# A change to a kernel

A Trainium2 kernel in Tile for eight cores. Each change is traced through the code before it is run; then its result is given, and at the end why.

## The inputs

From the reference program:

~~~python
kernel_name = 'mk_seq_postln_d1_jaxref_r8_02c4b4'
_drawn_inputs = setup_float32
def setup_float32(seed: int=0):
    np.random.seed(seed)
    _w = jnp.asarray
    def _L0_attn_setup():
        import jax, jax.numpy as jnp
        import numpy as np
        DIM = 128
        HEADS = 16
        DIM_HEAD = DIM // HEADS
        LATENT = DIM // 4
        SCALE = DIM_HEAD ** (-0.5)
        key = jax.random.key(0)
        ks = jax.random.split(key, 8)
        B, S = (2, 256)
        init = lambda k, shape, fan_in: jax.random.normal(k, shape, jnp.float32) * fan_in ** (-0.5)
        return {'x': jax.random.normal(ks[0], (B, S, DIM), jnp.float32), 'Wq': init(ks[1], (DIM, DIM), DIM), 'bq': jnp.zeros((DIM,), jnp.float32), 'Wl': init(ks[2], (DIM, LATENT), DIM), 'bl': jnp.zeros((LATENT,), jnp.float32), 'Wk': init(ks[3], (LATENT, DIM), LATENT), 'bk': jnp.zeros((DIM,), jnp.float32), 'Wv': init(ks[4], (LATENT, DIM), LATENT), 'bv': jnp.zeros((DIM,), jnp.float32), 'Wo': init(ks[5], (DIM, DIM), DIM), 'bo': jnp.zeros((DIM,), jnp.float32)}
    _L0_attn_in = _L0_attn_setup()
    def _L0_ffn_setup():
        import jax, jax.numpy as jnp
        import numpy as np
        B, L, H, E, FF, C = (4, 256, 128, 8, 512, 2)
        key = jax.random.key(0)
        ks = jax.random.split(key, 6)
        s = 0.02
        return {'x': jax.random.normal(ks[0], (B, L, H), dtype=jnp.float32), 'Wg': jax.random.normal(ks[1], (H, E), dtype=jnp.float32) * s, 'W1': jax.random.normal(ks[2], (E, H, FF), dtype=jnp.float32) * s, 'b1': jnp.zeros((E, FF), dtype=jnp.float32), 'W2': jax.random.normal(ks[3], (E, FF, H), dtype=jnp.float32) * s, 'b2': jnp.zeros((E, H), dtype=jnp.float32)}
    _L0_ffn_in = _L0_ffn_setup()
    _d = {'L0_attn_x': _L0_attn_in['x'], 'L0_attn_Wq': _L0_attn_in['Wq'], 'L0_attn_bq': _L0_attn_in['bq'], 'L0_attn_Wl': _L0_attn_in['Wl'], 'L0_attn_bl': _L0_attn_in['bl'], 'L0_attn_Wk': _L0_attn_in['Wk'], 'L0_attn_bk': _L0_attn_in['bk'], 'L0_attn_Wv': _L0_attn_in['Wv'], 'L0_attn_bv': _L0_attn_in['bv'], 'L0_attn_Wo': _L0_attn_in['Wo'], 'L0_attn_bo': _L0_attn_in['bo'], 'L0_ffn_Wg': _L0_ffn_in['Wg'], 'L0_ffn_W1': _L0_ffn_in['W1'], 'L0_ffn_b1': _L0_ffn_in['b1'], 'L0_ffn_W2': _L0_ffn_in['W2'], 'L0_ffn_b2': _L0_ffn_in['b2']}
    _x0 = _d['L0_attn_x']
    _d['L0_attn_x'] = jax.random.normal(jax.random.fold_in(jax.random.key(0), 1), (16, 256, 128), dtype=_x0.dtype)
    del _x0
    return _d
def setup_float32(seed=0):
    import zlib
    import numpy as np
    out = dict(_drawn_inputs(seed))
    spreads = {'L0_attn_bq': (0.0, 0.436),
     'L0_attn_bl': (0.0, 0.1),
     'L0_attn_bk': (0.0, 0.8),
     'L0_attn_bv': (0.0, 0.1),
     'L0_attn_bo': (0.0, 0.1),
     'L0_ffn_b1': (0.0, 0.427),
     'L0_ffn_b2': (0.0, 0.1)}
    factors = {}
    for name, (base, spread) in spreads.items():
        noise = np.random.default_rng([zlib.crc32(name.encode()), seed]).standard_normal(out[name].shape)
        drawn = base * np.exp(spread * noise) if base else spread * noise
        out[name] = jnp.asarray(drawn.astype(out[name].dtype))
    for name, factor in factors.items():
        out[name] = (out[name] * factor).astype(out[name].dtype)
    return out
def setup_inputs():
    return {k: jnp.asarray(v).astype(jnp.bfloat16) for k, v in setup_float32(0).items()}
~~~

## The kernel

This version passes the check below.

~~~python
import numpy as np
import ml_dtypes
import concourse.bass as bass
from concourse import mybir
from concourse.libnrt import CoreAddress, get_dma_mask_from_physical, logical_to_physical_core_id
BF16 = mybir.dt.bfloat16
FP16 = mybir.dt.float16
F32 = mybir.dt.float32
ALU = mybir.AluOpType
ACTF = mybir.ActivationFunctionType
AX = mybir.AxisListType
ET = mybir.EngineType
DIM = 128
NH = 16
DH = 8
LAT = 32
E = 8
FF = 512
K_SEL = 1024
EPS = 1e-5
SCALE = DH ** -0.5
NCAND = 16
SAFE = 72.0
NITER = 6
GROUPS = [list(range(8))]
def input_shard_spec():
    return {"L0_attn_x": (("core_a", "core_b", "hbm"), None, None)}
def _consts():
    p = np.arange(128)
    ident = np.eye(128, dtype=np.float32)
    heads = (p[:, None] // DH == p[None, :] // DH).astype(np.float32)
    cbf = heads.astype(ml_dtypes.bfloat16)
    cols = []
    c = p % NCAND
    offs = [2.0 * (c + 1) / 17.0 ** (i + 1) for i in range(NITER)] + [np.zeros(128)]
    cols.append(offs[0] - 1.0)
    for i in range(NITER):
        cols.append(offs[i + 1] - offs[i])
    for i in range(NITER):
        cols += [np.full(128, 2.0 / 17.0 ** (i + 1))] * NCAND
    cf = np.stack(cols, axis=1).astype(np.float32)
    cf = np.concatenate([cf, ident], axis=1).astype(np.float32)
    c16 = (p[:, None] % NCAND == np.arange(NCAND)[None, :]).astype(np.float16)
    return cbf, np.ascontiguousarray(cf), c16
def kernel(tc, ins, outs):
    nc = tc.nc
    out = outs[0]
    x_d = ins["L0_attn_x"]
    cbf_np, cf_np, c16_np = _consts()
    cbf_d = nc.inline_tensor(cbf_np, name="k_cbf")
    cf_d = nc.inline_tensor(cf_np, name="k_cf")
    c16_d = nc.inline_tensor(c16_np, name="k_c16")
    NCF = cf_np.shape[1]
    with tc.sbuf_pool(name="w", bufs=1) as wp, tc.sbuf_pool(name="work", bufs=4) as kp, \
            tc.psum_pool(name="small", bufs=1) as smp, tc.manual_schedule(engines={ET.PE, ET.Activation, ET.DVE, ET.Pool, ET.SP}):
        a2a_in = wp.tile([128, 512], F32, name="a2a_in")
        a2a_out = wp.tile([128, 512], F32, name="a2a_out")
        tau_all = wp.tile([128, 8, 1], F32, name="tau_all")
        o_mine = [wp.tile([128, 2, 128], BF16, name=f"o_mine{b}") for b in range(2)]
        o_all = [wp.tile([128, 8, 256], BF16, name=f"o_all{b}") for b in range(2)]
        with tc.collective(replica_groups=GROUPS, shared_outs=[a2a_out[:], tau_all[:], o_all[0][:], o_all[1][:]],
                           sems=5) as cc:
            s_tau, s_a2a, s_out = cc.sems[0], cc.sems[1:3], cc.sems[3:5]
            x_sb = wp.tile([128, 4, 128], BF16, name="x_sb")
            identt = wp.tile([128, 128], BF16, name="identt")
            ident = identt[:]
            heads = wp.tile([128, 128], BF16, name="heads")
            hm = wp.tile([128, NH], F32, name="hm")
            vmask = wp.tile([128, 4], F32, name="vmask")
            wl = wp.tile([128, 128], BF16, name="wl")
            wq = wp.tile([128, 128], BF16, name="wq")
            wk = wp.tile([128, 128], BF16, name="wk")
            wv = wp.tile([128, 128], BF16, name="wv")
            bl = wp.tile([128, 1], BF16, name="bl")
            bq = wp.tile([128, 1], BF16, name="bq")
            bo = wp.tile([128, 128], BF16, name="bo")
            wo = wp.tile([128, 128], BF16, name="wo")
            cf = wp.tile([128, NCF], F32, name="cf")
            m16 = wp.tile([128, NCAND], FP16, name="m16")
            wg = wp.tile([128, E], BF16, name="wg")
            wg0 = wp.tile([128, E], BF16, name="wg0")
            w1 = wp.tile([128, E, FF], BF16, name="w1")
            w10 = wp.tile([128, E, FF], BF16, name="w10")
            w2 = wp.tile([128, E, 4, 128], BF16, name="w2")
            b2z = wp.tile([128, 4, 128], BF16, name="b2z")
            dum = wp.tile([1, 8], F32, name="dum")
            onesb = wp.tile([128, 128], BF16, name="onesb")
            km = wp.tile([128, 2, 4, 256], BF16, name="km")
            nc.gpsimd.memset(identt[:], 0.0)
            nc.gpsimd.affine_select(out=identt[:], in_=identt[:], pattern=[[-1, 128]], compare_op=ALU.not_equal,
                                    fill=1.0, base=0, channel_multiplier=1)
            nc.vector.memset(onesb[:], 1.0)
            nc.vector.memset(dum[:], 0.0)
            nc.vector.memset(wl[:, LAT:128], 0.0)
            nc.vector.memset(bl[:], 0.0)
            nc.vector.memset(bl[LAT:LAT + 1, :], 1.0)
            nc.vector.memset(wk[:], 0.0)
            nc.vector.memset(wv[:], 0.0)
            nc.vector.memset(hm[:], 1.0)
            nc.vector.memset(km[:, 0], 0.0)
            def xload(eng, b):
                eng.dma_start(out=x_sb[:, 2 * b:2 * b + 2, :], in_=x_d[b].rearrange("(p i) d -> p i d", i=2))
            xload(nc.sync, 0)
            nc.scalar.dma_start(out=wl[:, 0:LAT], in_=ins["L0_attn_Wl"][:, :])
            nc.sync.dma_start(out=wq[:], in_=ins["L0_attn_Wq"][:, :])
            nc.scalar.dma_start(out=bl[0:LAT, :], in_=ins["L0_attn_bl"][:].unsqueeze(1))
            nc.sync.dma_start(out=wk[0:LAT, :], in_=ins["L0_attn_Wk"][:, :])
            nc.sync.dma_start(out=bq[:], in_=ins["L0_attn_bq"][:].unsqueeze(1))
            nc.gpsimd.dma_start(out=wk[LAT:LAT + 1, :], in_=ins["L0_attn_bk"][:].unsqueeze(0))
            xload(nc.sync, 1)
            nc.gpsimd.affine_select(out=hm[:], in_=hm[:], pattern=[[-DH, NH]], compare_op=ALU.is_ge,
                                    fill=0.0, base=0, channel_multiplier=1)
            nc.gpsimd.affine_select(out=hm[:], in_=hm[:], pattern=[[DH, NH]], compare_op=ALU.is_ge,
                                    fill=0.0, base=DH - 1, channel_multiplier=-1)
            nc.gpsimd.dma_start(out=wv[0:LAT, :], in_=ins["L0_attn_Wv"][:, :])
            nc.gpsimd.dma_start(out=wv[LAT:LAT + 1, :], in_=ins["L0_attn_bv"][:].unsqueeze(0))
            C0 = 0
            C1 = C0 + 1 + NITER
            C2 = C1 + NITER * NCAND
            identf = cf[:, C2:C2 + 128]
            nc.scalar.activation(dum[:], dum[:], ACTF.Exp)
            gbh = wp.tile([128, 128], BF16, name="gbh")
            gb = wp.tile([128, 4, E], F32, name="gb")
            mhalf = wp.tile([128, 4], F32, name="mhalf")
            half = wp.tile([128, 1], F32, name="half")
            latT = wp.tile([128, 512], BF16, name="latT")
            vaug = wp.tile([128, 4, NH, DH + 1], BF16, name="vaug")
            ht = wp.tile([128, 4, 128], BF16, name="ht")
            nc.vector.memset(vaug[:, :, :, DH:DH + 1], 1.0)
            nc.vector.memset(ht[:, :, 0:1], 1.0)
            nc.vector.memset(bo[:], 0.0)
            nc.vector.memset(gbh[:], 0.0)
            nc.gpsimd.memset(mhalf[:], -0.5)
            nc.gpsimd.memset(half[:], 0.5)
            nc.gpsimd.memset(km[:, 1], 0.0)
            nc.gpsimd.memset(b2z[:], 0.0)
            nc.gpsimd.memset(w10[0:1, :, :], 0.0)
            nc.sync.dma_start(out=wo[:], in_=ins["L0_attn_Wo"][:, :])
            nc.sync.dma_start(out=bo[0:1, :], in_=ins["L0_attn_bo"][:].unsqueeze(0))
            nc.sync.dma_start(out=cf[:], in_=cf_d[:, :])
            nc.sync.dma_start(out=heads[:], in_=cbf_d[:, :])
            nc.sync.dma_start(out=m16[:], in_=c16_d[:, :])
            nc.sync.dma_start(out=wg[:], in_=ins["L0_ffn_Wg"][:, :])
            nc.sync.dma_start(out=wg0[:], in_=ins["L0_ffn_Wg"][0:1, :].broadcast_to([128, E]))
            W1 = ins["L0_ffn_W1"]
            nc.sync.dma_start(out=w1[0:1, :, :], in_=ins["L0_ffn_b1"][:, :].unsqueeze(0))
            for g in range(2):
                es = slice(4 * g, 4 * g + 4)
                nc.sync.dma_start(out=w1[1:128, es, :], in_=W1[es, 1:128, :].rearrange("e h f -> h e f"))
                nc.sync.dma_start(out=w10[1:128, es, :],
                                  in_=W1[es, 0:1, :].rearrange("e h f -> h e f").broadcast_to([127, 4, FF]))
            for g in range(2):
                es = slice(4 * g, 4 * g + 4)
                nc.sync.dma_start(out=w2[:, es], in_=ins["L0_ffn_W2"][es].rearrange("e (c p) h -> p e c h", p=128))
            for t in range(4):
                nc.sync.dma_start(out=b2z[8 * t:8 * t + 8, t, :], in_=ins["L0_ffn_b2"][:, :])
            xT = wp.tile([128, 512], BF16, name="xT")
            qT = wp.tile([128, 512], BF16, name="qT")
            qm = wp.tile([128, 2, 4, 256], BF16, name="qm")
            h_sb = wp.tile([128, 4, 128], BF16, name="h_sb")
            hT = wp.tile([128, 4, 128], BF16, name="hT")
            def tok(b):
                return slice(b * 256, (b + 1) * 256)
            pools = {}
            def ps_pool(tag):
                return pools.get(tag, smp)
            def warm(n, tag):
                w_ps = ps_pool(tag).tile([128, 128], F32, name="w_ps", tag=tag)
                for _ in range(n):
                    nc.tensor.matmul(w_ps[:], lhsT=onesb[:], rhs=onesb[:], start=True, stop=True)
            def proj_x(b, tag):
                t_ps = smp.tile([128, 256], BF16, name="t_ps", tag=tag)
                for i in range(2):
                    nc.tensor.transpose(t_ps[:, i * 128:(i + 1) * 128], x_sb[:, 2 * b + i, :], ident)
                nc.vector.tensor_copy(xT[:, tok(b)], t_ps[:])
            def proj_lat(b, tag):
                lat_ps = smp.tile([128, 256], F32, name="lat_ps", tag=tag)
                nc.tensor.matmul(lat_ps[:], lhsT=wl[:], rhs=xT[:, tok(b)], start=True, stop=True)
                nc.vector.tensor_scalar(latT[:, tok(b)], lat_ps[:], bl[:], None, op0=ALU.add)
            def mul_q(b, dst):
                nc.tensor.matmul(dst, lhsT=wq[:], rhs=xT[:, tok(b)], start=True, stop=True)
            def proj_q(b, dst, eng):
                if eng is nc.scalar:
                    nc.scalar.activation(qT[:, tok(b)], dst, ACTF.Identity, bias=bq[:])
                else:
                    nc.vector.tensor_scalar(qT[:, tok(b)], dst, bq[:], None, op0=ALU.add)
            def proj_k(b, dst):
                nc.tensor.matmul(dst, lhsT=wk[:], rhs=latT[:, tok(b)], start=True, stop=True)
            def rows_k(b, src, r, eng):
                rows = slice(32 * r, 32 * r + 32)
                if eng is nc.scalar:
                    nc.scalar.copy(km[rows, b, r, :], src[rows, :])
                else:
                    nc.vector.tensor_copy(km[rows, b, r, :], src[rows, :])
            def mask_q(b, v):
                nc.vector.tensor_scalar(qm[:, b, v, :], qT[:, tok(b)], vmask[:, v:v + 1], None, op0=ALU.mult)
            def proj_v(b, tag):
                v_ps = smp.tile([128, 2, 128], F32, name="v_ps", tag=tag)
                for i in range(2):
                    t = 2 * b + i
                    nc.tensor.matmul(v_ps[:, i, :], lhsT=latT[:, t * 128:(t + 1) * 128], rhs=wv[:],
                                     start=True, stop=True)
                nc.vector.tensor_copy(vaug[:, 2 * b:2 * b + 2, :, 0:DH],
                                      v_ps[:].rearrange("p t (h d) -> p t h d", h=NH))
            UNITS = [(b, jb, rp, vp) for b in range(2) for rp in range(2) for vp in range(2) for jb in range(2)]
            s_tiles, p_tiles, pvs = {}, {}, {}
            def scores(g):
                b, jb, rp, vp = UNITS[g]
                s_ps = bigp.tile([128, 2, 2, 256], F32, name="s_ps", tag="bg")
                s_tiles[g] = s_ps
                for ri in range(2):
                    nc.tensor.matmul(s_ps[:, ri], lhsT=km[:, b, 2 * rp + ri, jb * 128:(jb + 1) * 128],
                                     rhs=qm[:, b, 2 * vp:2 * vp + 2, :], start=True, stop=True)
            def expo(g):
                pt = kp.tile([128, 2, 2, 256], BF16, name="pt")
                p_tiles[g] = pt
                nc.scalar.activation(pt[:], s_tiles.pop(g)[:], ACTF.Exp, scale=SCALE)
            def pvmul(g):
                b, jb, rp, vp = UNITS[g]
                blk = 2 * b + jb
                first = g % 8 == 0
                if first:
                    pvs[b] = smp.tile([128, 2, NH, DH + 1], F32, name="pv", tag="B" if b == 0 else "A")
                pv, pt = pvs[b], p_tiles.pop(g)
                for ri in range(2):
                    for vi in range(2):
                        h = 4 * (2 * rp + ri) + 2 * vp + vi
                        for ib in range(2):
                            nc.tensor.matmul(pv[:, ib, h, :], lhsT=pt[:, ri, vi, ib * 128:(ib + 1) * 128],
                                             rhs=vaug[:, blk, h, :], start=first, stop=(jb == 1),
                                             skip_group_check=True)
                            first = False
            ats, ys, mvs, rss, bnd_ps = {}, {}, {}, {}, {}
            at_all = wp.tile([128, 2, 2, 128], BF16, name="at_all")
            def att_norm(b, rp, n=1):
                pv, H2 = pvs[b], n * NH // 2
                hs = slice(rp * NH // 2, rp * NH // 2 + H2)
                rec = kp.tile([128, 2, H2], F32, name="rec")
                nc.vector.reciprocal(rec[:], pv[:, :, hs, DH])
                nc.vector.tensor_tensor(at_all[:, b].rearrange("p i (h d) -> p i h d", h=NH)[:, :, hs, :],
                                        pv[:, :, hs, 0:DH],
                                        rec[:].unsqueeze(3).broadcast_to([128, 2, H2, DH]), op=ALU.mult)
            def att_res(b, tag):
                yx = ps_pool(tag).tile([128, 272], F32, name="y_ps", tag=tag)
                bnd_ps[b] = yx
                y_ps = yx[:, 0:256].rearrange("p (i d) -> p i d", i=2)
                ys[b] = y_ps
                for i in range(2):
                    nc.tensor.matmul(y_ps[:, i, :], lhsT=ident, rhs=x_sb[:, 2 * b + i, :], start=(i == 0), stop=False,
                                     skip_group_check=True)
                    nc.tensor.matmul(y_ps[:, i, :], lhsT=onesb[:], rhs=bo[:], start=False, stop=False,
                                     skip_group_check=True)
            def att_T(b, tag):
                aT_ps = ps_pool(tag).tile([128, 2, 128], BF16, name="aT_ps", tag=tag)
                for i in range(2):
                    nc.tensor.transpose(aT_ps[:, i, :], at_all[:, b, i, :], ident)
                aT = kp.tile([128, 2, 128], BF16, name="aT")
                nc.vector.tensor_copy(aT[:], aT_ps[:])
                ats[b] = aT
            def att_out(b):
                aT = ats.pop(b)
                for i in range(2):
                    nc.tensor.matmul(ys[b][:, i, :], lhsT=aT[:, i, :], rhs=wo[:], start=False, stop=True,
                                     skip_group_check=True)
            def ln_stats(src, key):
                st = kp.tile([128, 2, 6], F32, name="st")
                mv = kp.tile([128, 2, 2], F32, name="mv")
                for i in range(2):
                    nc.vector.bn_stats(st[:, i, :], src[:, i, :])
                for i in range(2):
                    nc.vector.bn_aggr(mv[:, i, :], st[:, i, :])
                ve = kp.tile([128, 2], F32, name="ve")
                nc.vector.tensor_scalar(ve[:], mv[:, :, 1], EPS, None, op0=ALU.add)
                rs = kp.tile([128, 2], F32, name="rs")
                nc.gpsimd.tensor_tensor(rs[:], ve[:], mhalf[:, 0:2], op=ALU.pow)
                mvs[key], rss[key] = mv, rs
            def att_ht(b):
                for i in range(2):
                    nc.vector.tensor_scalar(ht[:, 2 * b + i, 1:128], ys[b][:, i, 1:128], mvs[b][:, i, 0:1],
                                            rss[b][:, i:i + 1], op0=ALU.subtract, op1=ALU.mult)
            def att_h(b):
                for i in range(2):
                    nc.vector.tensor_scalar(h_sb[:, 2 * b + i, :], ys[b][:, i, :], mvs[b][:, i, 0:1],
                                            rss[b][:, i:i + 1], op0=ALU.subtract, op1=ALU.mult)
            def ht_T(b, tag):
                hT_ps = ps_pool(tag).tile([128, 2, 128], BF16, name="hT_ps", tag=tag)
                for i in range(2):
                    nc.tensor.transpose(hT_ps[:, i, :], ht[:, 2 * b + i, :], ident)
                nc.vector.tensor_copy(hT[:, 2 * b:2 * b + 2, :], hT_ps[:])
            hTf = hT[:].rearrange("p t k -> p (t k)")
            def logits(b, tag):
                l_ps = ps_pool(tag).tile([128, 256], F32, name="l_ps", tag=tag)
                nc.tensor.matmul(l_ps[:], lhsT=wgr[:].rearrange("p e c -> p (e c)"), rhs=hTf[:, tok(b)],
                                 start=True, stop=True)
                nc.vector.tensor_copy(a2a_in[:, tok(b)], l_ps[:])
            lt = wp.tile([128, 4, E], F32, name="lt")
            lts = {}
            def logits_T(t):
                if t == 0:
                    lts[0] = smp.tile([128, 4, E], F32, name="lt_ps", tag="A")
                nc.tensor.matmul(lts[0][:, t, :], lhsT=a2a_in[:, t * 128:(t + 1) * 128],
                                 rhs=identf.rearrange("p (e c) -> p e c", c=NCAND)[:, :, 0],
                                 start=True, stop=True)
                if t == 3:
                    nc.vector.tensor_copy(lt[:], lts[0][:])
            wgp = wp.tile([128, E], BF16, name="wgp")
            wgr = wp.tile([128, E, NCAND], BF16, name="wgr")
            w1p = wp.tile([128, E, FF], BF16, name="w1p")
            sq = wp.tile([128, E], BF16, name="sq")
            bnd2 = wp.tile([128, 1], F32, name="bnd2")
            bnd = wp.tile([128, 1], F32, name="bnd")
            off = wp.tile([128, 1 + NITER], F32, name="off")
            stp = wp.tile([128, NITER, NCAND + 1], F32, name="stp")
            def prep_gate():
                nc.vector.tensor_sub(wgp[:], wg[:], wg0[:])
                nc.vector.tensor_copy(wgr[:], wgp[:].unsqueeze(2).broadcast_to([128, E, NCAND]))
                nc.vector.tensor_mul(sq[:], wg[:], wg[:])
            def prep_norm():
                nrm = bnd_ps[0][:, 264:264 + E]
                nc.tensor.matmul(nrm, lhsT=onesb[:], rhs=sq[:], start=False, stop=True, skip_group_check=True)
                nc.vector.tensor_reduce(bnd2[:], nrm, axis=AX.X, op=ALU.max)
                nc.vector.tensor_scalar(bnd2[:], bnd2[:], 128.0 * 1.05, 1e-12, op0=ALU.mult, op1=ALU.add)
                nc.gpsimd.tensor_tensor(bnd[:], bnd2[:], half[:], op=ALU.pow)
            def prep_steps():
                nc.vector.tensor_scalar(off[:], cf[:, C0:C1], bnd[:], None, op0=ALU.mult)
                nc.vector.tensor_scalar(stp[:, :, 0:NCAND], cf[:, C1:C2].rearrange("p (i c) -> p i c", c=NCAND),
                                        bnd[:], None, op0=ALU.mult)
            def prep_w1(e):
                nc.gpsimd.tensor_sub(w1p[:, e, :], w1[:, e, :], w10[:, e, :])
            FU = [(b, e) for b in range(2) for e in range(E)]
            u_tiles, h_tiles, y2s = {}, {}, {}
            ysb = wp.tile([128, E, 4, 128], BF16, name="ysb")
            def ffn1(f, half_):
                b, e = FU[f]
                if half_ == 0:
                    u_tiles[f] = fp.tile([128, 4, 256], F32, name="u_ps", tag="u")
                for c in (2 * half_, 2 * half_ + 1):
                    nc.tensor.matmul(u_tiles[f][:, c, :], lhsT=w1p[:, e, c * 128:(c + 1) * 128], rhs=hTf[:, tok(b)],
                                     start=True, stop=True)
            def gelu(f):
                hid = kp.tile([128, 4, 256], BF16, name="hid")
                h_tiles[f] = hid
                nc.scalar.activation(hid[:], u_tiles.pop(f)[:], ACTF.Gelu)
            def ffn2(f, i):
                b, e = FU[f]
                if i == 0:
                    y2s[f] = fp.tile([128, 2, 128], F32, name="y2", tag="y2")
                hid = h_tiles[f]
                for c in range(4):
                    nc.tensor.matmul(y2s[f][:, i, :], lhsT=hid[:, c, i * 128:(i + 1) * 128], rhs=w2[:, e, c, :],
                                     start=(c == 0), stop=(c == 3))
            def ffn_ev(f):
                b, e = FU[f]
                y2 = y2s.pop(f)
                if f in GATED:
                    for i in range(2):
                        nc.scalar.activation(ysb[:, e, 2 * b + i, :], y2[:, i, :], ACTF.Copy,
                                             scale=gb[:, 2 * b + i, e:e + 1])
                elif f % 4 == 3:
                    nc.scalar.copy(ysb[:, e, 2 * b:2 * b + 2, :], y2[:])
                else:
                    nc.vector.tensor_copy(ysb[:, e, 2 * b:2 * b + 2, :], y2[:])
            cmp = wp.tile([128, 512], FP16, name="cmp")
            srch = {"cand": off[:, 0:1]}
            def send_logits(b):
                inc = cc.remote_dma_broadcast_einops(a2a_out[:, tok(b)], a2a_in[:, tok(b)], remote_sem=s_a2a[b],
                                                     rearrange="R (S c) f -> S (R c) f")
                cc.wait_inc(s_a2a[b], inc, acquire=[a2a_out[:, tok(b)]])
            def search_init():
                n_ps = smp.tile([128, NCAND + 1], F32, name="n_ps", tag="B")
                nc.vector.memset(n_ps[:, NCAND:NCAND + 1], 1e9)
                srch["n"] = n_ps
            def search_first(b):
                if b == 0:
                    srch["cnt2"] = kp.tile([128, 2], FP16, name="cnt2")
                with nc.allow_low_precision(reason="counts up to 512 are exact in fp16"):
                    nc.vector.tensor_scalar(cmp[:, tok(b)], a2a_out[:, tok(b)], srch["cand"], 0.0, op0=ALU.is_ge,
                                            op1=ALU.add, accum_out=srch["cnt2"][:, b:b + 1])
                if b == 0:
                    nc.vector.tensor_add(stp[:, 0, NCAND:NCAND + 1], srch["cand"], off[:, 1:2])
            def search_count(it):
                cnt = kp.tile([128, 1], FP16, name="cnt")
                with nc.allow_low_precision(reason="counts up to 512 are exact in fp16"):
                    nc.vector.tensor_scalar(cmp[:], a2a_out[:], srch["cand"], 0.0, op0=ALU.is_ge, op1=ALU.add,
                                            accum_out=cnt[:])
                srch["cnt"] = cnt
                nc.vector.tensor_add(stp[:, it, NCAND:NCAND + 1], srch["cand"], off[:, it + 1:it + 2])
            def search_sum(it):
                parts = [srch["cnt2"][:, 0:1], srch["cnt2"][:, 1:2]] if it == 0 else [srch["cnt"][:]]
                for k, c in enumerate(parts):
                    nc.tensor.matmul(srch["n"][:, 0:NCAND], lhsT=c.broadcast_to([128, 128]), rhs=m16[:],
                                     start=(k == 0), stop=(k == len(parts) - 1))
            def search_update(it):
                ge = kp.tile([128, NCAND + 1], F32, name="ge")
                cand = kp.tile([128, 1], F32, name="cand")
                nc.vector.scalar_tensor_tensor(ge[:], srch["n"][:], float(K_SEL) - 0.5, stp[:, it, :],
                                               op0=ALU.is_ge, op1=ALU.mult, accum_out=cand[:])
                srch["cand"] = cand[:]
            def search_send():
                inc = cc.remote_dma_broadcast_einops(tau_all[:], srch["cand"], remote_sem=s_tau,
                                                     repeat="R p f -> S p R f")
                cc.wait_inc(s_tau, inc, acquire=[tau_all[:]])
            sg = wp.tile([128, 4, E], F32, name="sg")
            gT = wp.tile([128, 128], BF16, name="gT")
            zs = {}
            def gate_sig():
                nc.scalar.activation(sg[:], lt[:], ACTF.Tanh, scale=0.5)
                nc.vector.tensor_scalar(sg[:], sg[:], 0.5, 0.5, op0=ALU.mult, op1=ALU.add)
            def gates():
                gm = wp.tile([128, 4, E], F32, name="gm")
                nc.vector.tensor_tensor(gm[:], lt[:], tau_all[:].rearrange("p r f -> p (r f)").unsqueeze(1).broadcast_to([128, 4, E]), op=ALU.is_ge)
                nc.vector.tensor_tensor(gb[:], gm[:], sg[:], op=ALU.mult)
                nc.gpsimd.tensor_copy(gbh[:, 0:32].rearrange("p (t e) -> p t e", e=E), gb[:])
            def gates_T():
                gT_ps = smp.tile([128, 128], BF16, name="gT_ps", tag="A")
                nc.tensor.transpose(gT_ps[:], gbh[:], ident)
                nc.vector.tensor_copy(gT[:], gT_ps[:])
            dgs = {}
            def diag(t, e, eng):
                dg = dgp.tile([128, 128], BF16, name="dg", tag=f"dg{t}_{e}")
                dgs[t, e] = dg
                if eng == "v":
                    nc.vector.tensor_scalar(dg[:], ident, gb[:, t, e:e + 1], None, op0=ALU.mult)
                elif eng == "p":
                    nc.gpsimd.tensor_scalar(dg[:], ident, gb[:, t, e:e + 1], 1.0, op0=ALU.mult, op1=ALU.mult)
                else:
                    nc.scalar.activation(dg[:], ident, ACTF.Copy, scale=gb[:, t, e:e + 1])
            def comb_start(b, tag):
                z_ps = smp.tile([128, 2, 128], F32, name="z_ps", tag=tag)
                zs[b] = z_ps
                for i in range(2):
                    t = 2 * b + i
                    nc.tensor.matmul(z_ps[:, i, :], lhsT=ident, rhs=h_sb[:, t, :], start=(i == 0), stop=False,
                                     skip_group_check=True)
                    nc.tensor.matmul(z_ps[:, i, :], lhsT=gT[:], rhs=b2z[:, t, :], start=False, stop=False,
                                     skip_group_check=True)
            def comb(b, i, e, last):
                t = 2 * b + i
                lhsT = ident if 8 * b + e in GATED else dgs[t, e][:]
                nc.tensor.matmul(zs[b][:, i, :], lhsT=lhsT, rhs=ysb[:, e, t, :], start=False, stop=last,
                                 skip_group_check=True)
            nbs = {}
            def final_bias(b):
                nm = kp.tile([128, 2], F32, name="nm")
                nc.vector.tensor_scalar(nm[:], mvs[2 + b][:, :, 0], -1.0, None, op0=ALU.mult)
                nb = kp.tile([128, 2], F32, name="nb")
                nc.gpsimd.tensor_tensor(nb[:], nm[:], rss[2 + b][:], op=ALU.mult)
                nbs[b] = nb
            def final(b, i, on_act):
                z, mv, rs = zs[b], mvs[2 + b], rss[2 + b]
                if on_act:
                    nc.scalar.activation(o_mine[b][:, i, :], z[:, i, :], ACTF.Identity, scale=rs[:, i:i + 1],
                                         bias=nbs[b][:, i:i + 1])
                else:
                    nc.vector.tensor_scalar(o_mine[b][:, i, :], z[:, i, :], mv[:, i, 0:1], rs[:, i:i + 1],
                                            op0=ALU.subtract, op1=ALU.mult)
            def phys(arm, r):
                return logical_to_physical_core_id(arm.logical - arm.logical % 8 + r, arm.node_id_4)
            def deliver():
                ov = out[:, :, :].rearrange("(r b) (p i) d -> b p r (i d)", r=8, b=2, i=2)
                for arm in tc.SwitchCoreId([ET.Pool, ET.SP, ET.Activation], n=512):
                    me = arm.logical % 8
                    if me == 0:
                        for b in range(2):
                            nc.scalar.dma_start(out=ov[b][:, 0], in_=o_mine[b][:].rearrange("p t h -> p (t h)"))
                        for b in range(2):
                            inc = sum(get_dma_mask_from_physical(phys(arm, r), phys(arm, 0)).bit_count()
                                      for r in range(1, 8))
                            cc.wait_inc(s_out[b], inc, acquire=[o_all[b][:]])
                            nc.sync.dma_start(out=ov[b][:, 1:5], in_=o_all[b][:, 1:5])
                            nc.scalar.dma_start(out=ov[b][:, 5:8], in_=o_all[b][:, 5:8])
                    else:
                        to = CoreAddress.from_physical(phys(arm, 0))
                        for b in range(2):
                            cc.remote_dma(o_all[b][:, me, :], o_mine[b][:].rearrange("p t h -> p (t h)"),
                                          remote_sem=s_out[b], pid=to.pnc, routing_id=to.rid,
                                          dma_engine_mask=get_dma_mask_from_physical(phys(arm, me), phys(arm, 0)))
            mk = wp.tile([128, 2], F32, name="mk")
            flag = wp.tile([1, 1], mybir.dt.int32, name="flag")
            def k_max(b, src):
                nc.vector.tensor_reduce(mk[:, b:b + 1], src, axis=AX.X, op=ALU.max, apply_absolute_value=True)
            prod = wp.tile([128, 1], BF16, name="prod")
            overs = wp.tile([128, 1], BF16, name="overs")
            def bound_prod():
                mq = wp.tile([128, 1], F32, name="mq")
                nc.vector.tensor_reduce(mq[:], qT[:], axis=AX.X, op=ALU.max, apply_absolute_value=True)
                nc.vector.scalar_tensor_tensor(prod[:], mk[:, 0:1], mk[:, 1:2], mq[:], op0=ALU.max, op1=ALU.mult)
            def bound_heads():
                hs = bnd_ps[0][:, 256:257]
                nc.tensor.matmul(hs, lhsT=heads[:], rhs=prod[:], start=False, stop=True, skip_group_check=True)
                nc.vector.tensor_scalar(overs[:], hs, SAFE / SCALE, None, op0=ALU.is_gt)
            def bound_flag():
                n_over = bnd_ps[0][0:1, 258:259]
                nc.tensor.matmul(n_over, lhsT=overs[:], rhs=onesb[:, 0:1], start=False, stop=True,
                                 skip_group_check=True)
                nc.vector.tensor_copy(flag[:], n_over)
            def attention_max():
                with tc.For_i(0, 2, 1) as b, tc.For_i(0, 2, 1) as i, tc.For_i(0, 4, 1) as r:
                    s_ps = bigp.tile([128, 4, 256], F32, name="sx_ps", tag="bg")
                    for v in range(4):
                        nc.tensor.matmul(s_ps[:, v, :],
                                         lhsT=qm[:].rearrange("p b v t -> p (b v t)")[
                                             :, bass.ds(b * 1024 + i * 128 + v * 256, 128)],
                                         rhs=km[:].rearrange("p b r t -> p (b r t)")[
                                             :, bass.ds(b * 1024 + r * 256, 256)], start=True, stop=True)
                    nm = xp.tile([128, 4], F32, name="nm")
                    nc.vector.tensor_reduce(nm[:], s_ps[:], axis=AX.X, op=ALU.max)
                    nc.vector.tensor_scalar(nm[:], nm[:], -SCALE, None, op0=ALU.mult)
                    px = xp.tile([128, 4, 256], BF16, name="px")
                    for v in range(4):
                        nc.scalar.activation(px[:, v, :], s_ps[:, v, :], ACTF.Exp, scale=SCALE, bias=nm[:, v:v + 1])
                    t_ps = bigp.tile([128, 8, 128], BF16, name="tx_ps", tag="bg")
                    for k in range(8):
                        nc.tensor.transpose(t_ps[:, k, :], px[:, k // 2, (k % 2) * 128:(k % 2 + 1) * 128], ident)
                    pT = xp.tile([128, 8, 128], BF16, name="pT")
                    nc.vector.tensor_copy(pT[:], t_ps[:])
                    o_ps = bigp.tile([128, 4, DH + 1], F32, name="ox_ps", tag="bg")
                    D1 = DH + 1
                    for k in range(8):
                        nc.tensor.matmul(o_ps[:, k // 2, :], lhsT=pT[:, k, :],
                                         rhs=vaug[:].rearrange("p t h d -> p (t h d)")[
                                             :, bass.ds(b * (2 * NH * D1) + r * (4 * D1)
                                                        + ((k % 2) * NH + k // 2) * D1, D1)],
                                         start=(k % 2 == 0), stop=(k % 2 == 1))
                    nc.vector.tensor_copy(
                        pvs[1][:].rearrange("p i h d -> p (i h d)")[
                            :, bass.ds(i * (NH * D1) + r * (4 * D1), 4 * D1)].rearrange("p (h d) -> p h d", d=D1),
                        o_ps[:])
                    rx = xp.tile([128, 4], F32, name="rx")
                    nc.vector.reciprocal(rx[:], o_ps[:, :, DH])
                    nc.vector.tensor_tensor(
                        at_all[:].rearrange("p b i f -> p (b i f)")[
                            :, bass.ds(b * 256 + i * 128 + r * 32, 32)].rearrange("p (h d) -> p h d", d=DH),
                        o_ps[:, :, 0:DH], rx[:].unsqueeze(2).broadcast_to([128, 4, DH]), op=ALU.mult)
            with tc.psum_pool(name="big", bufs=3) as bigp:
                pools["bg"] = bigp
                warm(16, "B")
                proj_x(0, "A")
                q0 = bigp.tile([128, 256], F32, name="q0", tag="bg")
                k0 = bigp.tile([128, 256], F32, name="k0", tag="bg")
                warm(4, "B")
                proj_lat(0, "A")
                nc.vector.tensor_reduce(vmask[:], hm[:].rearrange("p (r v) -> p v r", v=4), axis=AX.X, op=ALU.add)
                mul_q(0, q0[:])
                proj_q(0, q0[:], nc.scalar)
                warm(4, "B")
                proj_k(0, k0[:])
                rows_k(0, k0, 0, nc.scalar)
                rows_k(0, k0, 1, nc.scalar)
                mask_q(0, 0)
                mask_q(0, 1)
                warm(7, "B")
                scores(0)
                scores(1)
                rows_k(0, k0, 2, nc.vector)
                rows_k(0, k0, 3, nc.vector)
                mask_q(0, 2)
                mask_q(0, 3)
                k_max(0, k0[:])
                proj_v(0, "A")
                proj_x(1, "B")
                qk1 = {}
                def side(g):
                    if g == 0:
                        proj_lat(1, "A")
                    elif g == 1:
                        t = smp.tile([128, 2, 256], F32, name="qk1", tag="A")
                        qk1["k"] = t[:, 1, :]
                        mul_q(1, t[:, 0, :])
                        proj_k(1, t[:, 1, :])
                        proj_q(1, t[:, 0, :], nc.vector)
                        for v in range(2):
                            mask_q(1, v)
                        for r in range(2):
                            rows_k(1, t[:, 1, :], r, nc.vector)
                    elif g == 2:
                        for r in range(2, 4):
                            rows_k(1, qk1["k"], r, nc.vector)
                        k_max(1, qk1["k"])
                        for v in range(2, 4):
                            mask_q(1, v)
                    elif g == 5:
                        proj_v(1, "A")
                        bound_prod()
                        prep_w1(0)
                        prep_w1(1)
                        prep_w1(2)
                    elif g == 6:
                        prep_gate()
                    elif g == 7:
                        att_norm(0, 0, 2)
                    elif g == 8:
                        att_T(0, "B")
                    elif g == 9:
                        att_res(0, "B")
                        att_out(0)
                        bound_heads()
                        ln_stats(ys[0], 0)
                    elif g == 10:
                        prep_norm()
                        bound_flag()
                        prep_w1(3)
                    elif g == 11:
                        att_norm(1, 0)
                        att_ht(0)
                        att_h(0)
                        prep_steps()
                        prep_w1(4)
                    elif g == 13:
                        warm(4, "bg")
                        ht_T(0, "B")
                    elif g == 14:
                        warm(4, "bg")
                    elif g == 15:
                        att_res(1, "B")
                        warm(5, "bg")
                for g in range(16):
                    expo(g)
                    if g + 2 < 16:
                        scores(g + 2)
                    pvmul(g)
                    side(g)
                    if g == 13:
                        over = nc.values_load(flag[:], engines=[ET.PE, ET.Activation, ET.DVE, ET.Pool, ET.SP])
                with tc.sbuf_pool(name="xp", bufs=2) as xp:
                    with tc.If(over != 0, preferred_fallthrough_block=False):
                        attention_max()
                        att_T(0, "bg")
                        att_res(0, "bg")
                        att_out(0)
                        ln_stats(ys[0], 0)
                        att_ht(0)
                        att_h(0)
                        ht_T(0, "bg")
            with tc.psum_pool(name="ffn", bufs=2, reuse_waits="tile") as fp, tc.sbuf_pool(name="dgp", bufs=1) as dgp:
                nc.scalar.activation(dum[:], dum[:], ACTF.Gelu)
                GATED = {13, 14, 15}
                ev = []
                def at(t, fn, *a):
                    ev.append((t, len(ev), fn, a))
                T0, TF = 2.65, 1.05
                at(-1, att_norm, 1, 1)
                at(0.8, att_T, 1, "A")
                at(0.9, ffn1, 0, 0)
                at(1.1, ffn1, 0, 1)
                at(1.5, att_out, 1)
                at(1.6, ffn1, 1, 0)
                at(1.8, ffn1, 1, 1)
                at(1.6, ln_stats, ys, 1)
                at(2.05, logits, 0, "A")
                at(3.0, send_logits, 0)
                at(3.3, att_ht, 1)
                at(4.3, ht_T, 1, "A")
                at(4.75, logits, 1, "A")
                at(5.4, send_logits, 1)
                at(5.45, search_first, 0)
                at(5.5, att_h, 1)
                at(6.2, search_init)
                at(2.1, prep_w1, 5)
                at(2.2, prep_w1, 6)
                at(2.3, prep_w1, 7)
                for t in range(4):
                    at(8.1 + 1.5 * t, logits_T, t)
                at(14.2, gate_sig)
                TS, TI = 7.4, 1.5
                at(TS, search_first, 1)
                for it in range(NITER):
                    if it:
                        at(TS + TI * it, search_count, it)
                    at(TS + TI * it + .74, search_sum, it)
                    at(TS + TI * it + 1.15, search_update, it)
                TE = TS + TI * NITER
                at(TE, search_send)
                TG = TE + 1.2
                at(TG, gates)
                for f in range(16):
                    base = T0 + TF * f
                    at(base - 1.0, gelu, f)
                    if f + 2 < 16:
                        at(base, ffn1, f + 2, 0)
                        at(base + .26, ffn1, f + 2, 1)
                    at(base + .53, ffn2, f, 0)
                    at(base + .79, ffn2, f, 1)
                    at(base + (1.4 if f % 4 == 3 or f in GATED else 1.1), ffn_ev, f)
                def diags(b, e0, e1, engs):
                    k = 0
                    for e in range(e0, e1):
                        if 8 * b + e in GATED:
                            continue
                        for i in range(2):
                            diag(2 * b + i, e, engs[k % len(engs)])
                            k += 1
                def combine(b, e0, e1):
                    for e in range(e0, e1):
                        for i in range(2):
                            comb(b, i, e, e == E - 1)
                at(TG + .4, gates_T)
                at(TG + .3, diags, 0, 0, 1, "v")
                at(TG + .41, diags, 0, 1, 8, "vpvpv")
                TC = T0 + TF * 15 + .6
                at(TC, comb_start, 0, "A")
                for e in range(8):
                    at(TC + .1 * e, combine, 0, e, e + 1)
                TZ = TC + 1
                at(TZ, ln_stats, zs, 0)
                at(TZ, final_bias, 0)
                at(TZ, comb_start, 1, "B")
                at(TZ, diags, 1, 0, 5, "vpva")
                for e in range(8):
                    at(TZ + .1 + .05 * e, combine, 1, e, e + 1)
                at(TZ + 1.5, final, 0, 0, True)
                at(TZ + 1.5, final, 0, 1, True)
                at(TZ + 1.2, ln_stats, zs, 1)
                at(TZ + 1.3, final_bias, 1)
                at(TZ + 2.3, final, 1, 0, False)
                at(TZ + 2.3, final, 1, 1, True)
                ev.sort(key=lambda q: (q[0], q[1]))
                for _, _, fn, a in ev:
                    if fn is ln_stats:
                        a = (a[0][a[1]], a[1] + (2 if a[0] is zs else 0))
                    fn(*a)
                deliver()
~~~

## The check

Each version is built for the chip and then run in the instruction-level simulator with its race detector on. The run must end, and the outputs must be finite and agree with the reference within bounds. A version can fail by a data race, a semaphore race, a deadlock, NaN or inf, wrong values, a read of memory that it has not written, or a refusal by the build. The simulator fills memory that was never written with NaN and refuses most reads of bytes that still belong to an earlier tile. Tile gives a tile its slot at its first write; tiles of one tag take their slots in the order in which the code first writes them, while other ready work may be reordered; a deadlock over slots is found when the kernel is built.

## Change 1, to the kernel above

~~~diff
--- before.py
+++ after.py
@@ -157,7 +157,6 @@
             xT = wp.tile([128, 512], BF16, name="xT")
             qT = wp.tile([128, 512], BF16, name="qT")
             qm = wp.tile([128, 2, 4, 256], BF16, name="qm")
-            h_sb = wp.tile([128, 4, 128], BF16, name="h_sb")
             hT = wp.tile([128, 4, 128], BF16, name="hT")
             def tok(b):
                 return slice(b * 256, (b + 1) * 256)
@@ -280,7 +279,7 @@
                                             rss[b][:, i:i + 1], op0=ALU.subtract, op1=ALU.mult)
             def att_h(b):
                 for i in range(2):
-                    nc.vector.tensor_scalar(h_sb[:, 2 * b + i, :], ys[b][:, i, :], mvs[b][:, i, 0:1],
+                    nc.vector.tensor_scalar(ht[:, 2 * b + i, 0:1], ys[b][:, i, 0:1], mvs[b][:, i, 0:1],
                                             rss[b][:, i:i + 1], op0=ALU.subtract, op1=ALU.mult)
             def ht_T(b, tag):
                 hT_ps = ps_pool(tag).tile([128, 2, 128], BF16, name="hT_ps", tag=tag)
@@ -297,7 +296,7 @@
             lts = {}
             def logits_T(t):
                 if t == 0:
-                    lts[0] = smp.tile([128, 4, E], F32, name="lt_ps", tag="A")
+                    lts[0] = smp.tile([128, 4, E], F32, name="lt_ps", tag="B")
                 nc.tensor.matmul(lts[0][:, t, :], lhsT=a2a_in[:, t * 128:(t + 1) * 128],
                                  rhs=identf.rearrange("p (e c) -> p e c", c=NCAND)[:, :, 0],
                                  start=True, stop=True)
@@ -352,7 +351,11 @@
             def ffn_ev(f):
                 b, e = FU[f]
                 y2 = y2s.pop(f)
-                if f in GATED:
+                if f in GATED - GATED_ACT:
+                    for i in range(2):
+                        nc.vector.tensor_scalar(ysb[:, e, 2 * b + i, :], y2[:, i, :], gb[:, 2 * b + i, e:e + 1],
+                                                None, op0=ALU.mult)
+                elif f in GATED:
                     for i in range(2):
                         nc.scalar.activation(ysb[:, e, 2 * b + i, :], y2[:, i, :], ACTF.Copy,
                                              scale=gb[:, 2 * b + i, e:e + 1])
@@ -367,7 +370,7 @@
                                                      rearrange="R (S c) f -> S (R c) f")
                 cc.wait_inc(s_a2a[b], inc, acquire=[a2a_out[:, tok(b)]])
             def search_init():
-                n_ps = smp.tile([128, NCAND + 1], F32, name="n_ps", tag="B")
+                n_ps = smp.tile([128, NCAND + 1], F32, name="n_ps", tag="A")
                 nc.vector.memset(n_ps[:, NCAND:NCAND + 1], 1e9)
                 srch["n"] = n_ps
             def search_first(b):
@@ -430,7 +433,7 @@
                 zs[b] = z_ps
                 for i in range(2):
                     t = 2 * b + i
-                    nc.tensor.matmul(z_ps[:, i, :], lhsT=ident, rhs=h_sb[:, t, :], start=(i == 0), stop=False,
+                    nc.tensor.matmul(z_ps[:, i, :], lhsT=ident, rhs=ht[:, t, :], start=(i == 0), stop=False,
                                      skip_group_check=True)
                     nc.tensor.matmul(z_ps[:, i, :], lhsT=gT[:], rhs=b2z[:, t, :], start=False, stop=False,
                                      skip_group_check=True)
@@ -603,12 +606,12 @@
                     elif g == 11:
                         att_norm(1, 0)
                         att_ht(0)
-                        att_h(0)
                         prep_steps()
                         prep_w1(4)
                     elif g == 13:
                         warm(4, "bg")
                         ht_T(0, "B")
+                        att_h(0)
                     elif g == 14:
                         warm(4, "bg")
                     elif g == 15:
@@ -629,16 +632,18 @@
                         att_res(0, "bg")
                         att_out(0)
                         ln_stats(ys[0], 0)
+                        nc.vector.memset(ht[:, 0:2, 0:1], 1.0)
                         att_ht(0)
+                        ht_T(0, "bg")
                         att_h(0)
-                        ht_T(0, "bg")
             with tc.psum_pool(name="ffn", bufs=2, reuse_waits="tile") as fp, tc.sbuf_pool(name="dgp", bufs=1) as dgp:
                 nc.scalar.activation(dum[:], dum[:], ACTF.Gelu)
                 GATED = {13, 14, 15}
+                GATED_ACT = {14, 15}
                 ev = []
                 def at(t, fn, *a):
                     ev.append((t, len(ev), fn, a))
-                T0, TF = 2.65, 1.05
+                T0, TF = 3.3, 1.06
                 at(-1, att_norm, 1, 1)
                 at(0.8, att_T, 1, "A")
                 at(0.9, ffn1, 0, 0)
@@ -647,22 +652,22 @@
                 at(1.6, ffn1, 1, 0)
                 at(1.8, ffn1, 1, 1)
                 at(1.6, ln_stats, ys, 1)
-                at(2.05, logits, 0, "A")
+                at(2.1, logits, 0, "A")
                 at(3.0, send_logits, 0)
                 at(3.3, att_ht, 1)
                 at(4.3, ht_T, 1, "A")
                 at(4.75, logits, 1, "A")
                 at(5.4, send_logits, 1)
                 at(5.45, search_first, 0)
-                at(5.5, att_h, 1)
-                at(6.2, search_init)
+                at(5.42, att_h, 1)
+                at(5.41, search_init)
                 at(2.1, prep_w1, 5)
                 at(2.2, prep_w1, 6)
                 at(2.3, prep_w1, 7)
                 for t in range(4):
                     at(8.1 + 1.5 * t, logits_T, t)
                 at(14.2, gate_sig)
-                TS, TI = 7.4, 1.5
+                TS, TI = 7.75, 1.5
                 at(TS, search_first, 1)
                 for it in range(NITER):
                     if it:
@@ -681,7 +686,7 @@
                         at(base + .26, ffn1, f + 2, 1)
                     at(base + .53, ffn2, f, 0)
                     at(base + .79, ffn2, f, 1)
-                    at(base + (1.4 if f % 4 == 3 or f in GATED else 1.1), ffn_ev, f)
+                    at(base + (1.4 if f % 4 == 3 or f in GATED_ACT else 1.1), ffn_ev, f)
                 def diags(b, e0, e1, engs):
                     k = 0
                     for e in range(e0, e1):
@@ -697,15 +702,18 @@
                 at(TG + .4, gates_T)
                 at(TG + .3, diags, 0, 0, 1, "v")
                 at(TG + .41, diags, 0, 1, 8, "vpvpv")
-                TC = T0 + TF * 15 + .6
+                TC = T0 + TF * 15 + .7
                 at(TC, comb_start, 0, "A")
                 for e in range(8):
                     at(TC + .1 * e, combine, 0, e, e + 1)
                 TZ = TC + 1
+                at(TC, diags, 1, 0, 1, "pp")
+                at(TC + .01, diags, 1, 1, 2, "aa")
+                at(TC + .02, diags, 1, 2, 3, "pv")
                 at(TZ, ln_stats, zs, 0)
                 at(TZ, final_bias, 0)
                 at(TZ, comb_start, 1, "B")
-                at(TZ, diags, 1, 0, 5, "vpva")
+                at(TZ, diags, 1, 3, 5, "v")
                 for e in range(8):
                     at(TZ + .1 + .05 * e, combine, 1, e, e + 1)
                 at(TZ + 1.5, final, 0, 0, True)
~~~

### Trace

**Step 1, hunks in order.**
1. `h_sb` (SBUF, [128, 4, 128]) is removed.
2. `att_h` now writes `ht[:, 2 * b + i, 0:1]` from `ys[b][:, i, 0:1]`.
3. `lt_ps` moves from tag A to tag B.
4. `ffn_ev` gains a VectorE branch for `GATED - GATED_ACT`.
5. `n_ps` moves from tag B to tag A.
6. `comb_start` reads `ht` instead of `h_sb`.
7. Side `g == 11` loses `att_h(0)`; `g == 13` gains it after `ht_T(0, "B")`.
8. The fallback block gains a memset of `ht[:, 0:2, 0:1]` and places `att_h(0)` after `ht_T(0, "bg")`.
9. `GATED_ACT = {14, 15}` is added and T0, TF become 3.3, 1.06.
10. `logits`, `att_h(1)`, `search_init` and TS move.
11. The `ffn_ev` offset tests `GATED_ACT`.
12. The constant term of TC becomes .7 and the `diags(1, ...)` call is split into four.

**Step 2, the dual use of ht.** Column 0 of `ht` starts as 1.0 through `nc.vector.memset(ht[:, :, 0:1], 1.0)`. That 1.0 multiplies row 0 of `w1p`, which carries `b1` less the zero in `w10[0:1]`. The transpose must therefore read column 0 while it is still 1.0, and `comb_start` must read it after the true value is written. For b=0 the code order is `att_ht(0)` at g=11, `ht_T(0)` at g=13, `att_h(0)` at g=13, then `comb_start` at TC. Columns 1:128 come from the same `tensor_scalar` formula that `h_sb` had. The values are right in code order, and the order imposes a dependency: the write by `att_h` must follow the two PE transposes that read `ht[:, 2 * b + i, :]`.

**Step 3, b=1 and tag B.** Does any tile take the slot of `ys[1]` before `att_h(1)` reads it? `att_res(1, "B")` at g=15 puts it in B. The new `att_h(1)` runs at 5.42. `ht_T(1, "A")` at 4.3 and `logits(1, "A")` at 4.75 are in A. `search_init` at 5.41 would have taken B, but it now takes A, after the `logits` copy. The next B tile is `lt_ps`, at 8.1. So `ys[1]` is fully read before B changes hands, and the transposes never need its slot.

**Step 4, b=0 and tag B.** The same question for `ys[0]`. `smp` is `tc.psum_pool(name="small", bufs=1)`, and `ps_pool("B")` finds no entry in `pools`, which only gets "bg", so it returns `smp`. Tag B has one slot. Its tiles by hand:
- g=0: `pv` for b=0, last read by `att_norm(0, 0, 2)` at g=7.
- g=8: `aT_ps`, read by the copy to `aT`.
- g=9: `yx`, which is `ys[0]` and `bnd_ps[0]`. It is read by `ln_stats` at 9, used by `bound_heads`, `prep_norm` and `bound_flag` at 9 and 10, and read by `att_ht(0)` at 11.
- g=13: `hT_ps`, first written by `nc.tensor.transpose(hT_ps[:, i, :], ht[:, 2 * b + i, :], ident)`.

Before the change, `att_h(0)` was the last reader of `yx` and ran at g=11, so the slot was free at 13. Now `att_h(0)` stands after `ht_T(0, "B")` and still reads `ys[b][:, i, 0:1]` from `yx`.

**Step 5, following the cycle.** The slot of `yx` is released only after all of its accessors, and `att_h(0)` is one of them. The first transpose into `hT_ps` needs that slot, so it waits for `att_h(0)` on VectorE. `att_h(0)` writes `ht[:, 0, 0:1]` and `ht[:, 1, 0:1]`, which the transposes read earlier in the code, so it waits for the transposes. VectorE also meets `nc.vector.tensor_copy(hT[:, 2 * b:2 * b + 2, :], hT_ps[:])` before `att_h(0)` in issue order; the Trainium skill states that VectorE's queue is strict FIFO. That copy waits for the transposes too. PE waits on VectorE and VectorE on PE.

Can another slot break it? Tag A holds `pv` for b=1 from g=8, and `hT_ps` is asked for under B in any case. Can reordering break it? The write-after-read on `ht` is a data dependency, so moving `att_h(0)` ahead is not allowed. The cycle does not depend on timing.

**Step 6, the fallback block.** Here `att_T`, `att_res` and `ht_T` use tag "bg" with bufs=3, so `aT_ps`, `yx` and `hT_ps` fit in three slots together, and `att_h(0)` after `ht_T` can read its `yx`. The memset restores column 0 to 1.0 before the second transpose. No cycle arises in this block; the ordinary path in side `g == 13` is the only place that asks for B again.

**Step 7, the new evacuation branch.** For f=13, `nc.vector.tensor_scalar` reads `y2` in PSUM with an F32 [128,1] scalar in SBUF and writes BF16 in SBUF. VectorE may read PSUM, and the pointer scalar does not count as a tensor input. Order: TG = 7.75 + 9 + 1.2 = 17.95 for `gates`; `ffn_ev(13)` is at 17.08 + 1.1 = 18.18. `gb` is written first. f=14 lands at 18.14 + 1.4 = 19.54 and f=15 at 20.6, both after `gates`. `GATED_ACT` is bound before `ffn_ev` is called.

**Step 8, tag A and the diags.** In A, `n_ps` runs from 5.41 to its last update at 7.75 + 7.5 + 1.15 = 16.4, `gT_ps` comes at 18.35 and `z_ps` at TC = 3.3 + 15.9 + .7 = 19.9. They follow each other with no reader left over. B takes `lt_ps` until t=3 at 12.6, then `z_ps` for b=1 at 20.9. The split diags cover e=0, 1, 2 and 3 to 4 for both i, ten tiles; e=5, 6, 7 are units 13 to 15 and use `ident`. The first combine for b=1 is at 21.0, after all of them.

**Step 9, weighing.** The later regions close. The remaining finding is certain on every schedule: in side `g == 13`, `hT_ps` needs the single B slot that `yx` keeps until `att_h(0)`, and `att_h(0)` needs the transposes into `hT_ps`. The expected outcome is a slot deadlock found while the kernel is built, before any value is computed.

Verdict before the run: it deadlocks (chance of passing: 4 in 100).

### Result

The version deadlocked.

~~~text
concourse.bass_interp.DeadlockException: Deadlock detected!
Tile hT_ps_555 (needed by I-556, InstMatmult from kernel.py::287) is waiting for a slot of tag 'B' of pool 'small' (bufs=1); all of that tag's slots are held by y_ps_464.
If the tiles on a line above must be live at the same time, raise bufs= for their tag or give some of them another tag.
Core 0, ins I-557, InstMatmult from kernel.py::287 deadlocked waiting for instruction I-556, InstMatmult from kernel.py::287 to start in instruction I-557
Core 0, ins I-558, InstTensorCopy from kernel.py::288 deadlocked waiting for instruction I-556, InstMatmult from kernel.py::287 to complete in instruction I-558
Core 0, ins I-558, InstTensorCopy from kernel.py::288 deadlocked waiting for instruction I-557, InstMatmult from kernel.py::287 to complete in instruction I-558
Core 0, ins I-559, InstTensorScalarPtr from kernel.py::282 deadlocked waiting for instruction I-556, InstMatmult from kernel.py::287 to complete in instruction I-559
Core 0, ins I-559, InstTensorScalarPtr from kernel.py::282 deadlocked waiting for instruction I-558, InstTensorCopy from kernel.py::288 to start in instruction I-559
Core 0, ins I-560, InstTensorScalarPtr from kernel.py::282 deadlocked waiting for instruction I-557, InstMatmult from kernel.py::287 to complete in instruction I-560
Core 0, ins I-560, InstTensorScalarPtr from kernel.py::282 deadlocked waiting for instruction I-559, InstTensorScalarPtr from kernel.py::282 to start in instruction I-560
Core 0, ins I-564, InstTensorLoad from kernel.py::627 deadlocked waiting for instruction I-557, InstMatmult from kernel.py::287 to start in instruction I-564
Core 0, ins I-565, InstTensorLoad from kernel.py::627 deadlocked waiting for instruction I-560, InstTensorScalarPtr from kernel.py::282 to start in instruction I-565
Core 0, ins I-570, InstMatmult from kernel.py::228 deadlocked waiting for instru
~~~

## Trying a fix

Steps 4 and 5 of the trace found this fault. `hT_ps_555` is the transpose tile of side `g == 13`, `y_ps_464` is `ys[0]`, I-556 and I-557 are the two transposes, I-558 is the copy, and I-559 and I-560 are `att_h(0)`. The printed message is cut at its last line.

~~~diff
--- before.py
+++ after.py
@@ -611,5 +611,5 @@
                     elif g == 13:
                         warm(4, "bg")
-                        ht_T(0, "B")
+                        ht_T(0, "bg")
                         att_h(0)
                     elif g == 14:
~~~

With `hT_ps` in "bg", the transposes no longer need `ys[0]` released, and `att_h(0)` can follow them. All `scores` calls are issued by then; units 14 and 15 hold two of three slots, and the third passes from unit 13 through `w_ps` to `hT_ps`. The tile fits, so PSUM does not grow. `att_res(1, "B")` waits only for `att_h(0)`. The later schedule, never reached by the failed build, is the remaining risk, but its orders close by hand. Chance of passing: 88 in 100.

The patched version passed the check.

The pass confirms that no slot deadlock is left and that the later schedule, which the failed build never reached, holds in the simulator; the patched version was not run on a chip. The patch cures the fault and keeps the whole change. `hT_ps` now shares the three slots of `big` with the scores and `warm` tiles. `ht_T(1, "A")` needs no mending, as `ys[1]` is in B. The fallback's values are not proven by this.

## Why change 1 failed

A slot is released only after its tile's last accessor, and an overwrite of bytes waits for their earlier readers. Where one instruction is both that last accessor and that overwrite, the tile written from those bytes needs another slot. The code gives the overlap on `ht`, and the message's slot line gives the holder.

In the first kernel `att_h(0)` stood at `g == 11`, ahead of `ht_T`, and wrote `h_sb`, so the slot was free by `g == 13`.

On a chip. The build stops while the instructions are being ordered, so no program exists and nothing reaches a chip.

The trace in hindsight. The forecast was right, by the true cause. Steps 4 and 5 decided it, and even the queue edge of step 5, from the copy to `att_h(0)`, appears in the message.

The numbers recount correctly, among them TG 17.95, `ffn_ev(13)` 18.18, TC 19.9 and the last search update 16.4. One sentence is too wide: step 6 calls side `g == 13` "the only place that asks for B again", but `att_res(1, "B")` at `g == 15`, `lt_ps` and `z_ps` for b=1 ask for it too. They come after the last reader of `ys[0]` in code order, so the forecast does not turn on it.

The patched version keeps the double use of column 0, the new `tensor_scalar` branch, the A/B swap and the fallback's `bg` tags, so its pass supports steps 2, 3, 7 and 8, and the absence of a slot cycle in step 6. Nothing printed shows that the fallback block was taken in the run, so its values rest on the code alone. No step rested on left-out lines.

To carry over. When a late reader of a PSUM tile is moved behind another use of the same single-slot tag, check whether that reader also has to wait for the tile that wants the slot; an in-place overwrite of the newer tile's input closes such a cycle, and so does an instruction ahead of the reader in its engine's fixed order that waits for the newer tile, as the copy from `hT_ps` does here.
